# A change to a kernel

A Trainium2 kernel in raw Bass. Each change is traced through the code before it is run; then its result is given, and at the end why.

## The inputs

The reference program's inputs, by name, type and shape:

~~~text
x: float32 [64, 32, 256]
itok_B_1_198: int32 [64]
itok_B_0_7: int32 [64]
itok_B_0_6: int32 [64]
itok_B_0_15: int32 [64]
L0_cond_weights: float32 [200, 32, 32]
L0_attn_Wq: float32 [2048, 256]
L0_attn_Wk: float32 [2048, 256]
L0_attn_Wv: float32 [2048, 256]
L0_attn_Wg: float32 [2048, 256]
L0_attn_Wo: float32 [256, 2048]
L0_attn_Ws1: float32 [16, 256]
L0_attn_Ws2: float32 [1024, 16]
L0_attn_bs2: float32 [1024]
L0_attn_g_norm_weight: float32 [128]
L0_cond2_Wg: float32 [256, 1024]
L0_cond2_Wu: float32 [256, 1024]
L0_cond2_Wd: float32 [1024, 256]
L0_cond2_Ag: float32 [8, 256, 16]
L0_cond2_Bg: float32 [8, 16, 1024]
L0_cond2_Au: float32 [8, 256, 16]
L0_cond2_Bu: float32 [8, 16, 1024]
L0_cond2_Ad: float32 [8, 1024, 16]
L0_cond2_Bd: float32 [8, 16, 256]
L0_ffn_w1: float32 [682, 256]
L0_ffn_w3: float32 [682, 256]
L0_ffn_w2: float32 [256, 682]
L1_cond_W: float32 [256, 256]
L1_cond_A: float32 [8, 16, 256]
L1_cond_Bm: float32 [8, 256, 16]
L1_cond_scalings: float32 [8]
L1_attn_W_qkv: float32 [256, 768]
L1_attn_b_qkv: float32 [768]
L1_attn_W_dense: float32 [256, 256]
L1_attn_b_dense: float32 [256]
L1_cond2_W: float32 [16, 256, 256]
L1_cond2_b: float32 [16, 256]
L1_ffn_w_gate_up: float32 [1408, 256]
L1_ffn_w_down: float32 [256, 704]
~~~

## The kernel

This version passes the check below. Parts that the changes do not touch are left out, as marked.

~~~python
from contextlib import ExitStack
import concourse.bass as bass
from concourse import mybir
from concourse.bass import ds
F32 = mybir.dt.float32
F32R = mybir.dt.float32r
BF16 = mybir.dt.bfloat16
I32 = mybir.dt.int32
ALU = mybir.AluOpType
ACT = mybir.ActivationFunctionType
AX = mybir.AxisListType
P = 128
B, T, D = 64, 32, 256
BPG = P // T
G = B // BPG
KD = D // P
H0, DK, M0 = 16, 128, 64
HQ = 4
NQ = H0 // HQ
QW = HQ * DK
SW = HQ * M0
# ... lines 22 to 24 left out
STEPS = NQ * G
# ... lines 26 to 31 left out
def attention0(nc, k, xres, x, cond, wcond, w_slices, wo, ws1, ws2b, ucol, gnorm, rope_cos, rope_sin, maskA, mask01, mask01_own):
    with ExitStack() as ctx:
# ... lines 34 to 38 left out
        QUAD = 4
        TOK = QUAD * P
        LAST = STEPS - 1
# ... lines 42 to 47 left out
        w_o = sb("w_o", [P, 2, HQ, D])
# ... lines 49 to 67 left out
        sclip = sb("sclip", [P, SW])
        es = sb("es", [P, SW])
        m01_r = sb("m01_r", [P, P], F32R)
        es_hi = sb("es_hi", [P, SW], F32R)
        es_lo = sb("es_lo", [P, SW], F32R)
        enz = sb("enz", [P, SW])
        esT_s = sb("esT_s", [P, SW])
        am = sb("am", [P, HQ, T])
        wm = sb("wm", [P, HQ, T])
        ok = sb("ok", [P, SW])
        ex = sb("ex", [P, SW])
        exz = sb("exz", [P, SW])
        mn = sb("mn", [P, HQ])
        sm = sb("sm", [P, HQ])
        sme = sb("sme", [P, HQ])
        pT_s = sb("pT_s", [P, SW])
        sq = sb("sq", [P, QW])
        ms = sb("ms", [P, HQ])
        mse = sb("mse", [P, HQ])
        mhalf = sb("mhalf", [P, HQ])
        rstd = sb("rstd", [P, HQ])
        og = sb("og", [P, QW])
        ogT_s = sb("ogT_s", [P, 2, QW])
        PJ = [psum(f"PJ{i}", [P, QW]) for i in range(2)]
# ... lines 92 to 95 left out
        OE = psum("OE", [P, QW])
# ... lines 97 to 99 left out
        products = [(t1c[:, :], t1s[:, :], t2c[:, :], t2s[:, :]), (gs[:, 1, :], og[:, :], sq[:, :], ogT_s[:, 0, :])]
        scratch = nc.dram_tensor("chosen_rows", (B, TW), F32, kind="Internal").ap()
        def heads(ap, n=HQ):
            return ap.rearrange("p (h d) -> p h d", h=n)
        both = pair[:, :, 0:2 * T].rearrange("p e (a t) -> p a e t", a=2)
# ... lines 105 to 112 left out
        def banks_of(j):
            return (PJ[0], PJ[1]) if j >= QUAD or j % 2 == 0 else (TA, TB)
# ... lines 115 to 117 left out
        TURNS = QUAD * (STEPS // QUAD)
        FIRST = QUAD + 1
# ... lines 120 to 129 left out
        wo_scaled = sem("wo_scaled")
# ... lines 131 to 133 left out
        x1_mm, x2_mm, v_mm, g_mm = sem("x1_mm"), sem("x2_mm"), sem("v_mm"), sem("g_mm")
        x1_cos, x1_sin, x2_cos, x2_sin, qk_add = [sem(n) for n in "x1_cos x1_sin x2_cos x2_sin qk_add".split()]
# ... lines 136 to 138 left out
        v_ev = sem("v_ev")
# ... lines 140 to 142 left out
        ok_mm, ok_z, ok_min, ok_exp = [sem(n) for n in ("ok_mm", "ok_z", "ok_min", "ok_exp")]
# ... lines 144 to 148 left out
        y_mm, y_add = sem("y_mm"), sem("y_add")
# ... lines 150 to 152 left out
        def _(sp):
# ... lines 154 to 158 left out
            sp.dma_start(xres[:, 0:G // 2, :], xg[:, 0:G // 2, :]).then_inc(x_in, 16)
            sp.dma_start(xres[:, G // 2:G, :], xg[:, G // 2:G, :]).then_inc(x_more, 16)
# ... lines 161 to 172 left out
            sp.dma_start(w_o[:, :, :, :].rearrange("p s h d -> p (s h) d"), wo[:, 0:2 * HQ, :]).then_inc(wo_in, 16)
            for n in range(LEAD, STEPS):
                m = (n - WO_AT) // G
                if n % G == WO_AT % G and 2 <= m < NQ:
                    sp.wait_ge(y_mm, (m - 1) * G)
                    sp.dma_start(w_o[:, m % 2, :, :], wo[:, m * HQ:(m + 1) * HQ, :]).then_inc(wo_in, 16)
# ... lines 179 to 182 left out
        def _(pool):
# ... lines 184 to 194 left out
            def rotate(j):
# ... lines 196 to 202 left out
                pool.tensor_tensor(to[:, 1, :], x2c[:, :], x1s[:, :], ALU.add).then_inc(qk_add, 1)
            def norm(i):
# ... lines 205 to 208 left out
                pool.tensor_tensor(heads(og[:, :]), heads(og[:, :]),
                                   rstd[:, :].unsqueeze(2).to_broadcast([P, HQ, DK]), ALU.mult).then_inc(o_norm, 1)
# ... lines 211 to 218 left out
                pool.tensor_tensor(es_lo[:, :], es[:, :], es_hi[:, :].bitcast(F32), ALU.subtract).then_inc(s_second, 1)
            for j in range(FIRST):
                if j == QUAD:
                    slots_low(0)
                rotate(j)
            split(G)
            pool.wait_ge(ld, 16 * LOADS)
            pool.wait_ge(wo_in, 16)
            def scale_out(m):
                w = w_o[:, m % 2, :, :]
                pool.tensor_scalar(w, w, gn_col[:, 0:1], 0.5, ALU.mult, ALU.mult).then_inc(wo_scaled, 1)
            scale_out(0)
            scale_out(1)
            for i in range(-1, STEPS):
                j, now, one, two = i + 1 + FIRST, i >= 0, i + 1 < STEPS, i + 2 < STEPS
                if one:
                    pool.wait_ge(ok_exp, HQ * (i + 2))
                    pool.wait_ge(pT_tr, i + 1)
                    pool.tensor_tensor(exz[:, :], ex[:, :], enz[:, :], ALU.mult).then_inc(p_z, 1)
                if two:
                    slots_low(i + 2)
                if now:
                    norm(i)
                if j < TURNS:
                    rotate(j)
                if now and LEAD + i < STEPS:
                    split(LEAD + i)
                m = i // G + 1
                if i % G == 12 and 2 <= m < NQ:
                    pool.wait_ge(wo_in, 16 * m)
                    scale_out(m)
        @block.tensor
        def _(pe):
            banks = (PJ[0], PJ[1], TA, TB, AW, SC, OE, OO)
            pe.wait_ge(x_in, 16)
            pe.wait_ge(bd_in, 16 * BPG)
            for g in range(G):
                if g == G // 2:
                    pe.wait_ge(x_more, 16)
                for c in range(KD):
                    m = pe.matmul(banks[g // 2][:, (g % 2 * KD + c) * P:(g % 2 * KD + c + 1) * P],
                                  xres[:, g, c * P:(c + 1) * P], bd[:, g, :], start=True, stop=True)
                if g % 2:
                    m.then_inc(hsT_mm, 1)
            def low_rank():
                pe.wait_ge(s1_second, 1)
                terms = [(c, w, h) for c in range(KD) for w, h in ((s1_hi, hs_hi), (s1_hi, hs_lo), (s1_lo, hs_hi))]
                for n, bank in enumerate((AW, SC, OE, OO)):
                    pe.wait_ge(hs_second, n + 5)
                    for j, (c, w, h) in enumerate(terms):
                        m = pe.matmul(bank[0:RW, :], w[:, c, :], h[:, c, n * 512:(n + 1) * 512],
                                      start=(j == 0), stop=(j == len(terms) - 1))
                    m.then_inc(uT_mm, 1)
            def quarter(j, half, done, part=slice(0, None)):
                _, slot, kind, pair, toks = turn_of(j)
                terms = [(c, w, h) for c in range(KD) for w, h in ((w_hi, hs_hi), (w_hi, hs_lo), (w_lo, hs_hi))]
                for n, (c, w, h) in list(enumerate(terms))[part]:
                    a = (kind * KD + c) * QW + (pair * 2 + half) * P
                    m = pe.matmul(banks_of(j)[half][:, :], w[:, slot, a:a + P], h[:, c, toks],
                                  start=(n == 0), stop=(n == len(terms) - 1))
                if part.stop is None:
                    m.then_inc(done, 1)
            def project(i, kind, bank, done, part=slice(0, None)):
                slot, toks = i // G % 2, slice(i % G * P, (i % G + 1) * P)
                terms = [(c, h, w) for c in range(KD) for h, w in ((hs_hi, w_hi), (hs_lo, w_hi), (hs_hi, w_lo))]
                for n, (c, h, w) in list(enumerate(terms))[part]:
                    a = (kind * KD + c) * QW
                    m = pe.matmul(bank[:, :], h[:, c, toks], w[:, slot, a:a + QW], start=(n == 0), stop=(n == len(terms) - 1))
                if part.stop is None:
                    m.then_inc(done, 1)
            def x1(j):
                if j < TURNS:
                    pe.wait_ge(v_ev, j - FIRST + 1)
                    if j >= G:
                        pe.wait_ge(w_second, j // G * G + 1 - G // 2)
                    quarter(j, 0, x1_mm)
            def x2(j):
                if j < TURNS:
                    pe.wait_ge(g_silu, j - FIRST + 1)
                    quarter(j, 1, x2_mm)
# ... lines 299 to 304 stand in the diff
            def proj_g(i, part):
                if part.start == 0:
                    pe.wait_ge(x2_sin, min(FIRST + i, TURNS))
                    pe.wait_ge(g_silu, i)
                project(i, 3, PJ[1], g_mm, part)
            def slots(i):
                pe.wait_ge(z_rec, i * 2)
                n = i // G
                pe.matmul(SC[:, 0:SW], uT[:, i % G * P:(i % G + 1) * P], w_s2[:, n * SW:(n + 1) * SW],
                          start=True, stop=True).then_inc(s_mm, 1)
            def running(i):
                pe.wait_ge(s_second, i + 1)
                pe.matmul(SC[:, SW:2 * SW], m01_r[:, :], es_hi[:, :], start=True, stop=False)
                pe.matmul(SC[:, SW:2 * SW], m01_r[:, :], es_lo[:, :], start=False, stop=True).then_inc(cum_mm, 1)
            def turn(bank, src, n, done):
                for h in range(n):
                    m = pe.transpose(bank[:, h * P:(h + 1) * P], src[:, h * P:(h + 1) * P], ident[:, :])
                m.then_inc(done, 1)
            def turn_es(i):
                pe.wait_ge(s_exp, i + 1)
                pe.wait_ge(ogT_ev, i - 1) if i >= 2 else None
                pe.wait_ge(qk_add, QUAD) if i == 0 else None
                turn(TB, es, SW // P, esT_tr)
            def scores(i):
                q, toks = i // QUAD, slice(i % QUAD * P, (i % QUAD + 1) * P)
                pe.wait_ge(qk_add, QUAD * (q + 1))
                pe.wait_ge(w2_mask, i)
                for a in range(2):
                    for s in range(2):
                        for b in range(BPG):
                            own = slice(toks.start + b * T, toks.start + (b + 1) * T)
                            for e in range(2):
                                rows = slice(e * M0, (e + 1) * M0)
                                m = pe.matmul(pair[b * T:(b + 1) * T, e, a * T:(a + 1) * T], turned[rows, q % 2, 1, a, s, own],
                                              turned[rows, q % 2, 0, a, s, own], start=(s == 0), stop=(s == 1),
                                              tile_position=(e * M0, b * T))
                m.then_inc(a_mm, 1)
# ... lines 342 to 348 stand in the diff
                        m = pe.matmul(OE[toks, h * M0:(h + 1) * M0], am[toks, h, :],
                                      es[toks, h * M0:(h + 1) * M0], start=True, stop=True, tile_position=(b * T, b * T))
                m.then_inc(ok_mm, 1)
            def turn_og(i):
                pe.wait_ge(esT_ev, min(i + 2, STEPS))
                pe.wait_ge(o_norm, i + 1)
                turn(TB, og, HQ, ogT_tr)
            def heads_out(i, part=(0, HQ)):
# ... lines 357 to 366 stand in the diff
            def turn_p(i):
                pe.wait_ge(p_z, i + 1)
                turn(TA, exz, SW // P, pT_tr)
            def slot_weights(i):
                pe.wait_ge(pT_ev, i + 1)
                pe.wait_ge(esT_ev, i + 1)
                for a in range(2):
                    for b in range(BPG):
                        own = slice(a * P + b * T, a * P + (b + 1) * T)
                        for e in range(2):
                            rows = slice(e * M0, (e + 1) * M0)
                            m = pe.matmul(pair[b * T:(b + 1) * T, e, a * T:(a + 1) * T], esT_s[rows, own], pT_s[rows, own],
                                          start=True, stop=True, tile_position=(e * M0, b * T))
                m.then_inc(w2_mm, 1)
            def values(i):
                pe.wait_ge(w2_mask, i + 1)
                pe.wait_ge(v_ev, i + 1)
                pe.wait_ge(o_gate, i)
                pe.wait_ge(o_sq, i)
                for h in range(HQ):
                    for b in range(BPG):
                        toks = slice(b * T, (b + 1) * T)
                        m = pe.matmul(OO[toks, h * P:(h + 1) * P], wm[toks, h, :], v_s[toks, i % 2, h * P:(h + 1) * P],
                                      start=True, stop=True, tile_position=(b * T, b * T))
                m.then_inc(o_mm, 1)
            A = slice(0, None)
            pe.wait_ge(w0_second, PARTS // 2)
            pe.wait_ge(hs_second, 4)
            for j in range(2):
                quarter(j, 0, x1_mm)
                quarter(j, 1, x2_mm)
            low_rank()
            for j in range(2, FIRST):
                pe.wait_ge(x1_sin, j - 1)
                quarter(j, 0, x1_mm)
                pe.wait_ge(x2_sin, j - 1)
                quarter(j, 1, x2_mm)
            pe.wait_ge(uT_ev, 4)
            pe.wait_ge(s2_second, 2)
            slots(0)
            pe.wait_ge(ld, 16 * LOADS)
            pe.wait_ge(m01_in, 1)
            running(0)
            for i in range(-1, STEPS):
                now, one, two = i >= 0, i + 1 < STEPS, i + 2 < STEPS
# ... lines 412 to 429 stand in the diff
                    slots(i + 2)
                if one:
                    proj_v(i + 1, A)
                    proj_g(i + 1, A)
                x1(i + 1 + FIRST)
                if two:
                    running(i + 2)
                x2(i + 1 + FIRST)
            heads_out(LAST - 1)
            turn_og(LAST)
            heads_out(LAST)
        @block.scalar
        def _(act):
            def copy(out_, in_, ready, n, done):
                act.wait_ge(ready, n)
                act.activation(out_, in_, ACT.Copy).then_inc(done, 1)
            def v_out(i):
                copy(v_s[:, i % 2, :], PJ[0][:, :], v_mm, i + 1, v_ev)
            def s_e(i):
                act.wait_ge(s_clip, i + 1)
                act.wait_ge(s_second, i)
                act.activation(es[:, :], sclip[:, :], ACT.Exp).then_inc(s_exp, 1)
            def s_high(i):
                act.wait_ge(cum_mm, i)
                act.activation(es_hi[:, :], sclip[:, :], ACT.Exp).then_inc(s_first, 1)
            def esT_out(i):
                act.wait_ge(w2_mm, i)
                copy(esT_s[:, :], TB[:, 0:SW], esT_tr, i + 1, esT_ev)
            def g_t(i):
                act.wait_ge(g_mm, i + 1)
                act.wait_ge(o_gate, i - 1) if i >= 2 else None
                act.activation(gs[:, i % 2, :], PJ[1][:, :], ACT.Tanh, scale=0.5).then_inc(g_tanh, 1)
            def split(n):
                slot, cols = n // G % 2, slice(n % G * SLICE, (n % G + 1) * SLICE)
                act.wait_ge(w_next[n % RING], 16 * ((n - G) // RING + 1))
                act.activation(w_hi[:, slot, cols], w_raw[:, n % RING, :], ACT.Copy).then_inc(w_first, 1)
            for j in range(PARTS):
                part = slice(j * G // PARTS, (j + 1) * G // PARTS)
                act.dma_start(w_raw0[j].rearrange("p (g n) -> p g n", n=SLICE),
                              w_slices[part, :, :].rearrange("g p n -> p g n")).then_inc(w0_in[j], 16)
            act.wait_ge(s1_in, 16)
            act.activation(s1_hi[:, :, :], w_s1[:, :, :], ACT.Copy).then_inc(s1_first, 1)
            act.wait_ge(s2_in, 32)
            for h in range(2):
                act.activation(w_s2[:, h * QW:(h + 1) * QW], s2_raw[h], ACT.Copy).then_inc(s2_first, 1)
            def w_high(j):
                act.wait_ge(w0_in[j], 16)
                act.activation(w_hi[:, 0, j * PART:(j + 1) * PART], w_raw0[j], ACT.Copy).then_inc(w_first, 1)
            w_high(0)
            w_high(1)
            for n, bank in enumerate((PJ[0], PJ[1], TA, TB, AW, SC, OE, OO)):
                act.wait_ge(hsT_mm, n + 1)
                act.activation(hs_hi[:, :, 2 * n * P:(2 * n + 2) * P].rearrange("p c (g r) -> p g c r", g=2),
                               bank[:, :].rearrange("p (g c r) -> p g c r", g=2, c=KD), ACT.Copy).then_inc(hs_first, 1)
            w_high(2)
            w_high(3)
            act.wait_ge(ld, 16 * LOADS)
            for n, bank in enumerate((AW, SC, OE, OO)):
                act.wait_ge(uT_mm, n + 1)
                act.activation(uT[:, n * 512:(n + 1) * 512], bank[0:RW, :], ACT.Identity, bias=u_col[:, 0:1]).then_inc(u_high, 1)
            act.activation(m01_r[:, :], m01[:, :], ACT.Copy).then_inc(m01_in, 1)
            s_e(0)
            s_high(0)
            split(G)
            def exps(i):
                act.wait_ge(ok_min, i + 1)
                act.wait_ge(p_z, i)
                act.wait_ge(p_sum, i)
                for h in range(HQ):
                    cols = slice(h * M0, (h + 1) * M0)
                    act.activation(ex[:, cols], ok[:, cols], ACT.Exp, scale=-1.0, bias=mn[:, h:h + 1]).then_inc(ok_exp, 1)
            def pT_out(i):
                act.wait_ge(w2_mm, i)
                copy(pT_s[:, :], TA[:, 0:SW], pT_tr, i + 1, pT_ev)
            def square(i):
                act.wait_ge(o_mm, i + 1)
                act.wait_ge(o_ms, i)
                act.activation(sq[:, :], OO[:, :], ACT.Square).then_inc(o_sq, 1)
            def ogT_out(i):
                act.wait_ge(y_mm, i - 1) if i >= 2 else None
                copy(ogT_s[:, i % 2, :], TB[:, :], ogT_tr, i + 1, ogT_ev)
            for i in range(-1, STEPS):
                now, one, two = i >= 0, i + 1 < STEPS, i + 2 < STEPS
                if now:
                    pT_out(i)
                if i >= 1:
                    ogT_out(i - 1)
                if one:
                    esT_out(i + 1)
                if now:
                    if LEAD + i < STEPS:
                        split(LEAD + i)
                    square(i)
                if one:
                    exps(i + 1)
                if two:
                    s_e(i + 2)
                if one:
                    v_out(i + 1)
                if two:
                    s_high(i + 2)
                if one:
                    g_t(i + 1)
            ogT_out(LAST)
        @block.vector
        def _(dve):
            dve.wait_ge(s1_first, 1)
            dve.tensor_tensor(s1_lo[:, :, :], w_s1[:, :, :], s1_hi[:, :, :].bitcast(F32), ALU.subtract).then_inc(s1_second, 1)
            low = slice(2 * RQ, RW)
            dve.wait_ge(s2_first, 2)
            for h in range(2):
                cols = slice(h * QW, (h + 1) * QW)
                dve.tensor_tensor(w_s2[low, cols], s2_raw[h][low, :], w_s2[low, cols].bitcast(F32), ALU.subtract).then_inc(s2_second, 1)
            for j in range(PARTS // 2):
                cols = slice(j * PART, (j + 1) * PART)
                dve.wait_ge(w_first, j + 1)
                dve.tensor_tensor(w_lo[:, 0, cols], w_raw0[j], w_hi[:, 0, cols].bitcast(F32), ALU.subtract).then_inc(w0_second, 1)
            for n, bank in enumerate((PJ[0], PJ[1], TA, TB, AW, SC, OE, OO)):
                dve.wait_ge(hs_first, n + 1)
                cols = slice(2 * n * P, (2 * n + 2) * P)
                dve.tensor_tensor(hs_lo[:, :, cols].rearrange("p c (g r) -> p g c r", g=2),
                                  bank[:, :].rearrange("p (g c r) -> p g c r", g=2, c=KD),
                                  hs_hi[:, :, cols].bitcast(F32).rearrange("p c (g r) -> p g c r", g=2),
                                  ALU.subtract).then_inc(hs_second, 1)
            dve.wait_ge(ld, 16 * LOADS)
            dve.wait_ge(s2_second, 2)
            def turned_by(out_, bank, table):
                by = "p (b t) -> p b t"
                return dve.tensor_tensor(out_.rearrange(by, t=T), bank[:, :].rearrange(by, t=T),
                                         table[:, :].unsqueeze(1).to_broadcast([P, TOK // T, T]), ALU.mult)
            def x1_by_cos(j):
                dve.wait_ge(x1_mm, j + 1)
                dve.wait_ge(qk_add, j if j >= FIRST else max(j - 1, 0))
                turned_by(products_of(j)[0][:, :], banks_of(j)[0], cosb).then_inc(x1_cos, 1)
            def x1_by_sin(j):
                turned_by(products_of(j)[1][:, :], banks_of(j)[0], sinb).then_inc(x1_sin, 1)
            def x2_by_both(j):
                dve.wait_ge(x2_mm, j + 1)
                turned_by(products_of(j)[2][:, :], banks_of(j)[1], cosb).then_inc(x2_cos, 1)
                turned_by(products_of(j)[3][:, :], banks_of(j)[1], sinb).then_inc(x2_sin, 1)
            def clip(i):
                dve.wait_ge(s_mm, i + 1)
                dve.wait_ge(s_first, i)
                dve.tensor_scalar(sclip[:, :], SC[:, 0:SW], CLAMP, -CLAMP, ALU.min, ALU.max).then_inc(s_clip, 1)
            def z(i, half):
                dve.wait_ge(cum_mm, i + 1)
                dve.wait_ge(p_z, i)
                cols = slice(half * SW // 2, (half + 1) * SW // 2)
                dve.reciprocal(enz[:, cols], SC[:, SW:2 * SW][:, cols]).then_inc(z_rec, 1)
            def silu(i):
                dve.wait_ge(g_tanh, i + 1)
                dve.scalar_tensor_tensor(out=gs[:, i % 2, :], in0=gs[:, i % 2, :], scalar=1.0, in1=PJ[1][:, :],
# ... lines 582 to 588 stand in the diff
                dve.wait_ge(ogT_tr, i)
                dve.tensor_tensor(og[:, :], OO[:, :], gs[:, i % 2, :], ALU.mult).then_inc(o_gate, 1)
            def u_low(n):
                dve.wait_ge(u_high, n + 1)
                rows, cols = slice(RQ, RQ + RS), slice(n * 512, (n + 1) * 512)
                dve.tensor_tensor(uT[rows, cols], (AW, SC, OE, OO)[n][rows, :], uT[rows, cols].bitcast(F32),
                                  ALU.subtract).then_inc(uT_ev, 1)
            def norm_sum(i):
                dve.wait_ge(o_sq, i + 1)
                dve.tensor_reduce(ms[:, :], heads(sq[:, :]), AX.X, ALU.add).then_inc(o_ms, 1)
                dve.wait_ge(o_ms, i + 1)
                dve.wait_ge(p_eps, i + 1)
                dve.wait_ge(o_rstd, i)
                dve.scalar_tensor_tensor(out=mse[:, :], in0=ms[:, :], scalar=1.0 / DK, in1=sme[:, :],
                                         op0=ALU.mult, op1=ALU.add).then_inc(o_eps, 1)
            def slot_max(i):
                dve.wait_ge(ok_mm, i + 1)
                dve.wait_ge(z_rec, 2 * i + 2)
                dve.wait_ge(ok_exp, HQ * i)
                dve.scalar_tensor_tensor(out=ok[:, :], in0=OE[:, 0:SW], scalar=-1.0, in1=enz[:, :],
                                         op0=ALU.mult, op1=ALU.mult).then_inc(ok_z, 1)
                dve.wait_ge(ok_z, i + 1)
                dve.tensor_reduce(mn[:, :], heads(ok[:, :]), AX.X, ALU.min).then_inc(ok_min, 1)
            def slot_sum(i):
                dve.wait_ge(ok_exp, HQ * (i + 1))
                dve.wait_ge(o_eps, i)
                dve.tensor_reduce(sm[:, :], heads(ex[:, :]), AX.X, ALU.add).then_inc(p_sum, 1)
                dve.wait_ge(p_sum, i + 1)
                dve.scalar_tensor_tensor(out=sme[:, :], in0=sm[:, :], scalar=RMS_EPS, in1=sm[:, :],
                                         op0=ALU.mult, op1=ALU.mult).then_inc(p_eps, 1)
            def mask_scores(i):
                dve.wait_ge(a_mm, i + 1)
                dve.wait_ge(ok_mm, i)
                dve.tensor_tensor(by_pairs(am), both, for_heads(mA), ALU.mult).then_inc(a_mask, 1)
            def mask_weights(i):
                dve.wait_ge(w2_mm, i + 1)
                dve.wait_ge(o_mm, i)
                dve.tensor_tensor(by_pairs(wm), both, for_heads(m01_own), ALU.mult).then_inc(w2_mask, 1)
            for j in range(FIRST):
                x1_by_cos(j)
                x1_by_sin(j)
                x2_by_both(j)
                if j == 1:
                    for n in range(4):
                        u_low(n)
            clip(0)
            z(0, 0)
            z(0, 1)
            for i in range(-1, STEPS):
                j, now, one, two = i + 1 + FIRST, i >= 0, i + 1 < STEPS, i + 2 < STEPS
                if now:
# ... lines 640 to 649 stand in the diff
                if now:
                    norm_sum(i)
                    gated(i)
                if one:
                    slot_sum(i + 1)
                    silu(i + 1)
                if j < TURNS:
                    x1_by_cos(j)
                    x1_by_sin(j)
                if two:
                    z(i + 2, 0)
                if j < TURNS:
                    x2_by_both(j)
            y_out(LAST - 1)
            y_out(LAST)
def mlp0(nc, k, xres, raw, following, idx, wg, wu, wd, ag, au, ad, bg, bu, bd, w1, w3, w2):
    F = wg.shape[2]
    FC = F // P
    W = 512
    RG = W // P
    NS = B * T // W
    BS = W // T
    H = w1.shape[2]
    HC = -(-H // P)
    hw = [min(P, H - m * P) for m in range(HC)]
    full = HC - 1
    SLOTS = raw.shape[1]
    with ExitStack() as ctx:
        sb, psum, sem = k.tools(ctx)
        def split(name, shape):
            return sb(name + "_hi", shape, F32R), sb(name + "_lo", shape, F32R)
        wg_p, wu_p, wd_p = split("wg", [P, KD, F]), split("wu", [P, KD, F]), split("wd", [P, FC, D])
        ag_p, au_p, ad_p = split("ag", [P, KD, P]), split("au", [P, KD, P]), split("ad", [P, FC, P])
        bg_p, bu_p, bd_p = split("bg", [P, F]), split("bu", [P, F]), split("bd2", [P, D])
        w1_s, w3_s, w2_s = sb("w1_s", [P, KD, H]), sb("w3_s", [P, KD, H]), sb("w2_s", [P, HC, D])
        t1, t3, t2 = sb("tern1", [P, KD, H], F32R), sb("tern3", [P, KD, H], F32R), sb("tern2", [P, HC, D], F32R)
        sums = sb("sums", [P, 4])
        scl = sb("scl", [P, 12])
        ones = sb("ones", [P, P])
        idx_i, idx_f = sb("idx2_i", [P, B], I32), sb("idx2_f", [P, B])
        hot = sb("hot2", [P, B])
        x_st = sb("x_st2", [P, RG, D])
        xT = split("xT2", [P, KD, W])
        ugm, uum = sb("ugm", [P, W]), sb("uum", [P, W])
        adm = ugm
        ug_p, uu_p, adm_p = split("ugm", [P, W]), split("uum", [P, W]), split("adm", [P, W])
        th = sb("th2", [P, 2, W])
        t = sb("t2", [P, W])
        h = sb("h2", [P, 2, W])
        hT = split("hT2", [P, 2, W])
        zT = split("zT2", [P, KD, W])
        bank = [psum(f"m{i}", [P, W]) for i in range(8)]
        (ld, ones_set, idx_cast, hot_set, nrm, x_copy, xT_tr, xT_first, xT_second, u_mm, u_mask, u_first, u_second,
         gate_mm, up_mm, tanh, t_mul, h_mul, h_first, h_second, dn_mm, ad_mask, ad_first, ad_second, z_mm, z_first,
         z_second, x_add) = [sem("m0_" + n) for n in (
            "ld ones_set idx_cast hot_set nrm x_copy xT_tr xT_first xT_second u_mm u_mask u_first u_second "
            "gate_mm up_mm tanh t_mul h_mul h_first h_second dn_mm ad_mask ad_first ad_second z_mm z_first "
            "z_second x_add").split()]
        following_in, ad_mm, h_last, f_last, ug_mask = [
            sem("m0_" + n) for n in "following_in ad_mm h_last f_last ug_mask".split()]
        w_in = [sem(f"m0_w_in{n}") for n in range(6)]
        w_first, w_second, w_late = sem("m0_w_first"), sem("m0_w_second"), sem("m0_w_late")
        tern_in, tern_abs, tern_sum, tern_done = [sem("m0_tern_" + n) for n in "in abs sum done".split()]
        f_tanh, f_t, f_h, f_first, f_second, f_dn, h1_mm, h3_mm = [sem("m0_" + n) for n in (
            "f_tanh f_t f_h f_first f_second f_dn h1_mm h3_mm").split()]
        pieces = [[(ag, ag_p), (au, au_p)], [(wg, wg_p)], [(bg, bg_p), (bu, bu_p)], [(wu, wu_p)], [(wd, wd_p)],
                  [(ad, ad_p), (bd, bd_p)]]
        EARLY = 4
        TERN_AT = 4
        def flat(ap):
            return ap if len(ap.shape) == 2 else ap.rearrange("p a b -> p (a b)")
        def parts_of(n):
            at = 0
            for src, (hi, lo) in pieces[n]:
                width = int(hi.shape[1]) if len(hi.shape) == 2 else int(hi.shape[1] * hi.shape[2])
                whole = tuple([slice(None)] * len(hi.shape))
                yield raw[:, n % SLOTS, at:at + width], src, flat(hi[whole]), flat(lo[whole])
                at += width
        def low(eng, n, done):
            eng.wait_ge(w_first, n + 1)
# ... lines 730 to 947 left out
        def _(dve):
# ... lines 949 to 952 left out
            def x_out(i):
                dve.tensor_copy(x_st[:, :, :], xres[:, ds(i * RG, RG), :]).then_inc(x_copy, 1)
# ... lines 955 to 963 left out
            def gated(n, m, s, tanh_done, t_done, other_mm, h_done, high_free, low_free, free_at):
                dve.wait_ge(tanh_done, n)
                dve.scalar_tensor_tensor(out=t[s, :], in0=th[s, m % 2, :], scalar=1.0, in1=bank[m % 2][s, :],
                                         op0=ALU.add, op1=ALU.mult).then_inc(t_done, 1)
# ... lines 968 to 977 left out
            def absolute(w, col, p=P):
                return dve.tensor_reduce(sums[0:p, col:col + 1], w, AX.XY if len(w.shape) == 3 else AX.X, ALU.add,
# ... lines 980 to 985 left out
            def prepare(m):
# ... lines 987 to 994 left out
                elif m == 4:
                    dve.wait_ge(tern_sum, 1)
                    link(dve.tensor_copy(scl[:, 0:4], bank[7][:, 0:4]))
                    link(dve.tensor_tensor(scl[:, 2:3], scl[:, 2:3], scl[:, 3:4], ALU.add))
# ... lines 999 to 1009 left out
            def step(i, nxt=True, far=True):
# ... lines 1011 to 1045 left out
                for r in range(RG):
                    xr = xres[:, ds(i * RG + r, 1), :].rearrange("p a d -> p (a d)")
                    m = dve.scalar_tensor_tensor(out=xr, in0=bank[4 + r][:, 0:D], scalar=scl[:, 8:9], in1=xr,
                                                 op0=ALU.mult, op1=ALU.add)
# ... lines 1050 to 1080 left out
def attention1(nc, k, xres, here, last):
    idx_i, wc_s, aa_s, bm_s, scal_s, wqkv_s, bqkv_s, wden_s, bden_s, cneg_s, rcos_s, rsin_s = here
    HD, NH = 16, 16
    with ExitStack() as ctx:
# ... lines 1085 to 1095 left out
        S = psum("S3", [P, 4, 512])
# ... lines 1097 to 1100 left out
        (following_in, b_add, idx_cast, hot_set, x_copy, xT_tr, xT_ev, a_mm, a_mask, c_mm, cT_ev, qk_mm, v_mm, qk_add,
         v_add, r_cos, r_sin, r_sum, qT_tr, kT_tr, qT_ev, kT_ev, s_mm, s_cut, s_max, s_sub, s_exp, s_sum, s_rec, e_tr,
         o_mm, o_nrm, oT_tr, oT_ev, y_mm, y_add, pads) = [sem("a1_" + n) for n in (
            "following_in b_add idx_cast hot_set x_copy xT_tr xT_ev a_mm a_mask c_mm cT_ev qk_mm v_mm qk_add "
            "v_add r_cos r_sin r_sum qT_tr kT_tr qT_ev kT_ev s_mm s_cut s_max s_sub s_exp s_sum s_rec e_tr "
            "o_mm o_nrm oT_tr oT_ev y_mm y_add pads").split()]
# ... lines 1107 to 1126 left out
        def _(pool):
            pool.memset(qk[:, :, :], 0.0).then_inc(pads, 1)
            def front(g):
# ... lines 1130 to 1138 left out
                pool.tensor_tensor(rot, r1[:, :, :], r2[:, :, :], ALU.add).then_inc(r_sum, 1)
            def bias(g):
                pool.wait_ge(x_copy, g + 1)
                xr = xres[:, ds(g, 1), :].rearrange("p a d -> p (a d)")
                pool.tensor_tensor(xr, xr, bden_s[:, :], ALU.add).then_inc(b_add, 1)
# ... lines 1144 to 1158 left out
        def _(pe):
# ... lines 1160 to 1192 left out
            def turn_qk(g, then=True):
                pe.wait_ge(r_sum, g + 1)
                for n, (bank, done) in enumerate(((QK, qT_tr), (KT, kT_tr))):
                    if n == 1:
                        pe.wait_ge(kT_ev, g)
                    for a in range(4):
                        if then and n == 1 and a == 3:
                            pe.wait_ge(e_tr, g)
                            pe.wait_ge(v_add, g)
                            pe.wait_ge(y_add, g - 1)
# ... lines 1203 to 1266 left out
            pe.wait_ge(y_add, G - 1)
# ... lines 1268 to 1271 left out
        def _(act):
            def x_out(g):
                act.activation(x_st[:, :], xres[:, ds(g, 1), :].rearrange("p a d -> p (a d)"), ACT.Copy).then_inc(x_copy, 1)
# ... lines 1275 to 1317 left out
        def _(dve):
# ... lines 1319 to 1329 left out
            def qk_out(g):
                dve.wait_ge(qk_mm, g + 1)
                dve.tensor_tensor(qk[:, :, 0:HD], heads(QK[:, :]), heads(bqkv_s[:, 0:2 * D]), ALU.add).then_inc(qk_add, 1)
            def v_out(g):
                dve.wait_ge(v_mm, g + 1)
                dve.tensor_tensor(v[:, g % 2, :], A[:, 0:D], bqkv_s[:, 2 * D:3 * D], ALU.add).then_inc(v_add, 1)
            def cut(g):
                dve.wait_ge(s_mm, g + 1)
                dve.tensor_tensor(s[:, :, :].rearrange("p (r a) j -> p r a j", r=4),
                                  S[:, :, 0:4 * T].rearrange("p r (a j) -> p r a j", a=4),
                                  cneg_s[:, :].unsqueeze(1).unsqueeze(1).to_broadcast([P, 4, 4, T]), ALU.add).then_inc(s_cut, 1)
# ... lines 1341 to 1349 left out
            def total(g):
                dve.tensor_reduce(sm[:, :], ex[:, :, :], AX.X, ALU.add).then_inc(s_sum, 1)
# ... lines 1352 to 1358 left out
            def y_out(g):
                dve.wait_ge(y_mm, g + 1)
                dve.wait_ge(b_add, g + 1)
                xr = xres[:, ds(g, 1), :].rearrange("p a d -> p (a d)")
                dve.tensor_tensor(xr, O[:, 0:D], xr, ALU.add).then_inc(y_add, 1)
            def rounding(g):
# ... lines 1365 to 1372 left out
                dve.tensor_scalar(w, w, rc, RND, ALU.mult, ALU.add).then_inc(wq_rnd, 1)
                if not isinstance(g, int) or n < last.R1:
                    dve.wait_ge(wq_rnd, n + 1)
                    dve.tensor_scalar(w, w, -RND, sc, ALU.add, ALU.mult).then_inc(wq_int, 1)
# ... lines 1377 to 1428 left out
def mlp1(nc, k, xres, out, last):
# ... lines 1430 to 1434 left out
    with ExitStack() as ctx:
# ... lines 1436 to 1466 left out
        def _(sp):
            def store(g):
                sp.wait_ge(x_add, g + 1)
                sp.dma_start(out[g * P:(g + 1) * P, :], xres[:, g, :]).then_inc(st, 16)
# ... lines 1471 to 1479 left out
        def _(pool):
# ... lines 1481 to 1489 left out
            def add(g):
                pool.wait_ge(d_ev, g + 1)
                pool.tensor_tensor(xres[:, g, :], xres[:, g, :], xo[:, g % 2, :], ALU.add).then_inc(x_add, 1)
            square(0)
            square(1)
            for g in range(G):
                if g + 2 < G:
                    square(g + 2)
                if g >= 1:
                    add(g - 1)
            add(G - 1)
        @block.tensor
        def _(pe):
            def turn_x(g):
# ... lines 1504 to 1507 left out
                for c in range(KD):
                    m = pe.transpose(XY[:, c * P:(c + 1) * P], xres[:, g, c * P:(c + 1) * P], k.ident[:, :])
# ... lines 1510 to 1642 left out
        def _(dve):
# ... lines 1644 to 1650 left out
            def front(g):
# ... lines 1652 to 1661 left out
                dve.tensor_scalar(ys[:, g % 2, :], Y[:, 0:D], r[:, 2:3], RND, ALU.mult, ALU.add).then_inc(y_rnd, 1)
            def hidden(g):
                dve.wait_ge(g_tanh, 2 * g + 2)
                dve.scalar_tensor_tensor(out=hh[:, :], in0=th[:, :], scalar=1.0, in1=GU[:, 0:I1], op0=ALU.add,
# ... lines 1666 to 1671 left out
            def quantise(g):
# ... lines 1673 to 1683 left out
                dve.tensor_scalar(h, h, r[:, 7:8], RND, ALU.mult, ALU.add).then_inc(h_rnd, 1)
# ... lines 1685 to 1696 left out
            dve.tensor_scalar(w2qT[:, 0:HC - 1, P:D], HT[:, 0:(HC - 1) * P].rearrange("p (m c) -> p m c", c=P), -RND, None, ALU.add)
            dve.tensor_scalar(w2qT[0:hw[-1], HC - 1, P:D], HT[0:hw[-1], (HC - 1) * P:HC * P], -RND, None, ALU.add).then_inc(w2_second, 1)
# ... lines 1699 to 1713 left out
def build(nc, a, out):
    with ExitStack() as whole:
# ... lines 1716 to 1735 left out
        xres = sb("xres", [P, G, D])
# ... lines 1737 to 1744 left out
        attention0(nc, k, xres, *[a[n] for n in ATT0])
# ... lines 1746 to 1748 left out
        mlp0(nc, k, xres, raw, loads1, *[a[n] for n in MLP0])
        last = Last(sb, *[a[n] for n in MLP1])
        attention1(nc, k, xres, here1, last)
        renew()
        mlp1(nc, k, xres, out, last)
# ... lines 1754 to 1757 left out
def layout(i):
# ... lines 1759 to 1763 left out
    by_half = np.arange(QW).reshape(HQ // 2, 2, 2, DK // 2).transpose(0, 2, 1, 3).ravel()
    w = np.stack([rows(i["L0_attn_W" + c].T).reshape(P, KD, NQ, QW)[..., by_half if c in "qk" else slice(None)] for c in "qkvg"], 3)
    slices = w.transpose(2, 0, 3, 1, 4).reshape(NQ, P, G, SLICE).transpose(0, 2, 1, 3).reshape(STEPS, P, SLICE)
# ... lines 1767 to 1830 left out
~~~

## The check

Each version is built for the chip and then run in the instruction-level simulator with its race detector on. The run must end, and the outputs must be finite and agree with the reference within bounds. A version can fail by a data race, a semaphore race, a deadlock, NaN or inf, wrong values, a read of memory that it has not written, or a refusal by the build. The simulator fills memory that was never written with NaN and refuses most reads of bytes that still belong to an earlier tile. The race detector takes semaphore waits and drains, with what follows from them, as order. Queue order serves between TensorE's matmuls and transposes, except in the row-tile case below; on another engine it does not order a compute instruction's write after an earlier compute instruction's read, whatever the distance. It also counts as data races, when nothing orders them, two engines on one PSUM bank and 32-partition quadrant, reads included; two matmuls from different row tiles of one tiling mode into one bank and quadrant; and two Pool instructions in which different Q7 cores both read or both write the same 16 partitions, the cores being counted from each operand's start partition. A wait on an engine's compute instruction covers its earlier compute instructions. Most reads of SBUF or PSUM bytes last written under another tensor's name are refused, padding included.

## Change 1, to the kernel above

~~~diff
--- before.py
+++ after.py
@@ -299,6 +299,7 @@
             def proj_v(i, part):
                 if part.start == 0:
                     pe.wait_ge(x1_sin, min(FIRST + i, TURNS))
+                    pe.wait_ge(y_add, i - 2) if i >= 3 else None
                     pe.wait_ge(v_ev, i)
                     pe.wait_ge(w_second, i // G * G + 1)
                 project(i, 2, PJ[0], v_mm, part)
@@ -342,7 +343,6 @@
             def slot_scores(i):
                 pe.wait_ge(a_mask, i + 1)
                 pe.wait_ge(ok_z, i)
-                pe.wait_ge(y_add, i - 2) if i >= 3 else None
                 for h in range(HQ):
                     for b in range(BPG):
                         toks = slice(b * T, (b + 1) * T)
@@ -357,10 +357,10 @@
                 if part[0] == 0:
                     pe.wait_ge(ogT_ev, i + 1)
                     pe.wait_ge(y_add, i)
-                    pe.wait_ge(ok_z, min(i + 3, STEPS))
+                    pe.wait_ge(x1_sin, min(i + 3 + FIRST, TURNS))
                     pe.wait_ge(wo_scaled, i // G + 1)
                 for h in range(*part):
-                    m = pe.matmul(OE[:, SW:SW + D], ogT_s[:, i % 2, h * P:(h + 1) * P], w_o[:, i // G % 2, h, :],
+                    m = pe.matmul(PJ[0][:, 0:D], ogT_s[:, i % 2, h * P:(h + 1) * P], w_o[:, i // G % 2, h, :],
                                   start=(h == 0), stop=(h == HQ - 1))
                 if part[1] == HQ:
                     m.then_inc(y_mm, 1)
@@ -412,18 +412,22 @@
                 if now:
                     turn_p(i)
                 if i >= 2:
-                    heads_out(i - 2, (0, 2))
+                    heads_out(i - 2, (0, 1))
                 if i >= 1:
                     turn_og(i - 1)
                 if now:
                     slot_weights(i)
                 if i >= 2:
-                    heads_out(i - 2, (2, HQ))
+                    heads_out(i - 2, (1, 2))
                 if one:
                     turn_es(i + 1)
                     scores(i + 1)
+                if i >= 2:
+                    heads_out(i - 2, (2, 3))
                 if now:
                     values(i)
+                if i >= 2:
+                    heads_out(i - 2, (3, HQ))
                 if one:
                     slot_scores(i + 1)
                 if two:
@@ -582,7 +586,7 @@
                                          op0=ALU.add, op1=ALU.mult).then_inc(g_silu, 1)
             def y_out(i):
                 dve.wait_ge(y_mm, i + 1)
-                dve.tensor_tensor(xres[:, i % G, :], OE[:, SW:SW + D], xres[:, i % G, :], ALU.add).then_inc(y_add, 1)
+                dve.tensor_tensor(xres[:, i % G, :], PJ[0][:, 0:D], xres[:, i % G, :], ALU.add).then_inc(y_add, 1)
             def gated(i):
                 dve.wait_ge(g_silu, i + 1)
                 dve.wait_ge(o_sq, i + 1)
@@ -640,10 +644,11 @@
                     mask_weights(i)
                 if now and one:
                     z(i + 1, 1)
+                if one:
+                    mask_scores(i + 1)
                 if i >= 2:
                     y_out(i - 2)
                 if one:
-                    mask_scores(i + 1)
                     slot_max(i + 1)
                 if two:
                     clip(i + 2)
~~~

### Trace

1. The hunks, in order.
 - `proj_v(i)` gains `pe.wait_ge(y_add, i - 2) if i >= 3`; it writes PJ[0].
 - `slot_scores` loses the same wait; it writes OE.
 - `heads_out` swaps the `ok_z` wait for `x1_sin >= min(i + 3 + FIRST, TURNS)` and moves its output from OE[:, 256:512] to PJ[0][:, 0:256].
 - The PE loop splits `heads_out(i - 2)` into four single-head parts, placed around `turn_og`, `slot_weights`, `scores` and `values`.
 - `y_out` on DVE reads PJ[0][:, 0:256].
 - In the DVE loop `mask_scores(i + 1)` now precedes `y_out(i - 2)`.

2. Constants: T=32, P=128, BPG=4, G=16, NQ=4, so STEPS=64. QUAD=4, FIRST=5, TURNS=64. PJ[0] is [128, 512] fp32, one whole 2 KiB bank. Its users in the loop are `proj_v` (PE), `v_out` (ACT read), `x1` through `quarter(j, 0, ...)` (PE, j >= 4), `x1_by_cos` and `x1_by_sin` (DVE reads), and now `heads_out` and `y_out`. The new output is 256 fp32 columns from column 0. It fits one bank, is written by the PE and read by VectorE with a single PSUM input, so the operands are legal.

3. Can the four parts lose the accumulation? Head 0 carries `start=True` and head 3 `stop=True`. Between them the PE writes TB, the banks behind `pair`, and OO, while `proj_v` and `x1`, the other writers of PJ[0], come after head 3. The Trainium skill on PSUM says a first_mm clears bits over the bank and quadrants it writes. No other start falls in PJ[0] between heads 0 and 3, so the sum survives.

4. Does `proj_v` wait for the reader of y? In iteration i, `proj_v(i + 1)` waits for y_add >= i - 1, which is `y_out(i - 2)`, the group just finished. At i=2, `proj_v(3)` waits for 1, covering `y_out(0)`. At i=62, `proj_v(63)` waits for 61, covering `y_out(60)`. That write is ordered.

5. Could that wait deadlock? At i=2, DVE reaches `y_out(0)` after `mask_weights(2)`, z(3,1) and `mask_scores(3)`. These need w2_mm, cum_mm and a_mm from PE instructions before `values(2)`. `values(2)` needs w2_mask 3, v_ev 3, o_gate 2 and o_sq 2, all produced before this y_out. Head 3 then raises y_mm to 1. Moving `mask_scores` earlier supplies a_mask before `slot_scores(3)`. No cycle appears in the printed lines.

6. Does removing the y_add wait from `slot_scores` expose OE? Its remaining loop reader is `slot_max`, reading columns 0:256 and raising ok_z. `pe.wait_ge(ok_z, i)` covers the previous one, and y no longer occupies that bank.

7. Is the start of `heads_out` ordered after the previous reader of PJ[0]? Trip i=2: `heads_out(0, (0, 1))` follows `x1(7)` of iteration 1. It waits for x1_sin >= 8, which is `x1_by_sin(7)`; an engine wait covers its earlier cos read. `x1(7)` itself had waited for v_ev >= 3, so `v_out(2)` is done. Trip i=30: x1_sin >= 36 covers j=35, written in iteration 29. Trip i=58: x1_sin >= 64 covers j=63, written in iteration 57. All are closed by the new wait and `x1`'s v_ev wait.

8. What happens after the turns run out? At i=59 the last writer of PJ[0] is `proj_v(59)` of iteration 58, since `x1(64)` does nothing. Its reader is `v_out(59)`, on ACT in iteration 58. `running(60)` at the end of PE iteration 58 waits for s_second >= 61. Pool raises that from es_hi made by `s_high(60)`, which follows `v_out(59)` on ACT. The Pool wait for s_first stands in the omitted lines, so this cover rests on a part not visible. It applies only while `i + 2 < STEPS`, that is through i=61.

9. The last trip. In PE iteration 62, `one` is true and `two` is false: `proj_v(63)` and `proj_g(63)` are issued, `x1(68)` and `x2(68)` return at once, and `running(64)` is absent. Iteration 63 starts with `turn_p(63)`, then `heads_out(61, (0, 1))`, a start=True write to PJ[0][:, 0:256]. The reader needing protection is `v_out(63)`, `copy(v_s[:, i % 2, :], PJ[0][:, :], v_mm, i + 1, v_ev)`. It sits in ACT iteration 62 after `exps(63)` and raises v_ev to 64.

10. Every wait between those two PE writes is tested.
 - `proj_g(63)`: x2_sin >= 64 is old; g_silu >= 63 comes from `silu(62)`, fed by `g_t(62)` in ACT iteration 61.
 - `turn_p(63)`: p_z >= 64 follows Pool's `ok_exp` wait of 256, met by `exps(63)`, which precedes `v_out(63)`, and pT_tr 63.
 - `heads_out(61)`: ogT_ev >= 62 comes from `ogT_out(61)`, near the start of ACT iteration 62; y_add >= 61 is `y_out(60)`; x1_sin >= 64 was reached long ago; wo_scaled >= 4 is old.
 - Pool's earlier s_first dependence reaches only `s_high(63)` of ACT iteration 61, after `v_out(62)`.

 None reaches `v_out(63)`. The first PE wait for v_ev >= 64 is in `values(63)`, after heads 0, 1 and 2 have already been issued.

11. Consequence: the ACT read of PJ[0] and the PE write of columns 0:256 are unordered, in the same bank, quadrants and bytes. PE queue order does not constrain ACT. The skill's PSUM page asks for a semaphore guard by bank and quadrant. Even if `v_out(63)` usually ends first, because exz and the transposes lie between, no wait records that order.

12. The tail: `heads_out(62)` waits for y_add >= 62 and `heads_out(63)` for 63, while v_ev 64 is already covered by `values(63)`. Those two are safe.

13. Forecast: the steady loop is ordered and no deadlock shows. The finding is the final-trip conflict on PJ[0] between `v_out(63)` and `heads_out(61, (0, 1))`, which the race detector should report on any schedule since no semaphore chain joins them. A data race is expected.

Verdict before the run: it fails with a data race (chance of passing: 5 in 100).

### Result

The version failed with a data race.

~~~text
PsumBankConflict: PSUM bank conflict (core 0): PE WRITE(PJ0) and the earlier Activation READ(PJ0) both use PSUM bank 0, partitions 0-31, and nothing orders them: the earlier instruction is Activation instruction #835 and engine PE is only synchronized with Activation instructions through #834.
Prior Instruction I-12821 : ACT Activation wait:S[v_mm]>=64 out=[dt.float32@v_s_set+512:[[1024, 128], [1, 512]]] in=[dt.float32@PJ0_set:[[512, 128], [1, 512]], 0, 1, 0] func=ActivationFunctionType.Copy  update:S[v_ev]++1
Current Instruction I-10774 :  PE Matmult wait:S[wo_scaled]>=4 out=[dt.float32@PJ0_set:[[512, 128], [1, 256]]] in=[dt.float32@w_o_set+1024:[[2048, 128], [1, 256]], dt.float32@ogT_s_set+512:[[1024, 128], [1, 128]]] start_tensor_calc=True stop_tensor_calc=False tile_size=(128, 128) tile_position=(0, 0) 
~~~

## Trying a fix

Steps 9 to 11 found it: Activation #835 is `v_out(63)`, waiting for v_mm 64 and reading all of PJ0; the PE write is head 0 of `heads_out(61)`. PE is synchronized only through #834. The repair must supply `v_ev >= min(i + 3, STEPS)`, since `v_out(i + 2)` reads the last `proj_v`.

~~~diff
--- before.py
+++ after.py
@@ -359,4 +359,5 @@
                     pe.wait_ge(y_add, i)
                     pe.wait_ge(x1_sin, min(i + 3 + FIRST, TURNS))
+                    pe.wait_ge(v_ev, min(i + 3, STEPS))
                     pe.wait_ge(wo_scaled, i // G + 1)
                 for h in range(*part):
~~~

`heads_out(61)` now waits for v_ev 64, which `v_out(63)` raises. While turns remain, `x1` has already waited for the same count, so only the last trips gain order. `v_out(63)` needs `proj_v(63)` and `exps(63)`, both fed by PE work before trip 63, so no cycle appears. The cap of 64 keeps the tail satisfiable. Another fault behind the first message is the remaining risk, mainly in omitted lines. Chance of passing: 90 in 100.

The patched version passed the check.

The run confirms that the added `v_ev` wait closes the reported race and that no other fault stops the check; the patched version was not run on a chip. It cures the fault: the PE write now follows the ACT read. Only head 0 of `heads_out(61)` gains order, as `x1` or, likely, `running` covered earlier groups. It gives up that head's overlap with `v_out(63)`; no printed line needs further mending.

## Why change 1 failed

The deciding rule is in the check and on the Trainium skill's PSUM page: a PE write and an ACT read in one bank and quadrant must be ordered. Before the change y went to `OE`, guarded by `ok_z`; `proj_v` protected `PJ[0]` with `pe.wait_ge(v_ev, i)`. On a chip an overlap raises an error and spoils the read, and an early write replaces values not yet copied.

The trace in hindsight. The forecast was right, and by the true cause. Steps 9 and 10 decided it, and they hold: they followed the nearest chain only as far as `exps(63)`.

Beyond step 10, `slot_weights(63)` waits for pT_ev 64, raised by `pT_out(63)` after `v_out(63)` on ACT, so head 0 alone was exposed.

Step 8 rested on a Pool wait in left-out lines. The detector named no conflict for the earlier groups, which fits its cover through iteration 61, though the added wait now covers them as well. The patched version keeps the four-part split, the moved `y_add` wait and the new DVE order.

To carry over. When an output moves into a PSUM bank that other work shares, check that a wait, or a chain of waits, orders the new access against every access by another engine to the same bank and quadrants, and run the last trips by hand, where a capped count such as `min(i + 3 + FIRST, TURNS)` and skipped steps may no longer supply the order.
